# A change to a kernel

A Trainium2 kernel in raw Bass. Each change is traced through the code before it is run; then its result is given, and at the end why.

## The inputs

From the reference program:

~~~python
kernel_name = 'mk_gnn_preln_d2_gnn_r32_03bb27'
~~~

The reference program's inputs, by name, type and shape:

~~~text
x: float32 [3125, 256]
src: int32 [50000]
dst: int32 [50000]
edge_weight: float32 [50000]
L0_gnn_W: float32 [256, 256]
L0_gnn_b: float32 [256]
L1_gnn_Wq: float32 [256, 256]
L1_gnn_bq: float32 [256]
L1_gnn_Wk: float32 [256, 256]
L1_gnn_bk: float32 [256]
L1_gnn_Wv: float32 [256, 256]
L1_gnn_bv: float32 [256]
L1_gnn_Wskip: float32 [256, 256]
L1_gnn_bskip: float32 [256]
L1_gnn_Wo: float32 [256, 256]
L1_gnn_bo: float32 [256]
L1_gnn_W1: float32 [256, 1024]
L1_gnn_b1: float32 [1024]
L1_gnn_W2: float32 [1024, 256]
L1_gnn_b2: float32 [256]
L1_gnn_g1: float32 [256]
L1_gnn_be1: float32 [256]
L1_gnn_g2: float32 [256]
L1_gnn_be2: float32 [256]
~~~

## The kernel

This version passes the check below. Parts that the changes do not touch are left out, as marked.

~~~python
import concourse.bass as bass
from concourse import mybir
from concourse.alu_op_type import AluOpType as ALU
from contextlib import ExitStack
def gnn_two_layers(nc, a, out):
    f32, bf16, i32 = mybir.dt.float32, mybir.dt.bfloat16, mybir.dt.int32
    ACT = mybir.ActivationFunctionType
    AX = mybir.AxisListType
    P = 128
    N, D = a["x"].shape
    E = a["src"].shape[0]
    NT = -(-N // P)
# ... lines 13 to 15 left out
    T = -(-(-(-E // P) + NT) // (2 * CT)) * 2 * CT
    C = T // CT
# ... lines 18 to 20 left out
    TP = T // TG
# ... lines 22 to 24 left out
    FK = F // P
    DK = D // P
    AW = D + H
# ... lines 28 to 38 left out
    brk_rep = scratch("brk_rep", (T, H, 2 * P), f32)
    run_lin = scratch("run_lin", (2, T), f32)
    key_lin = scratch("key_lin", (T * P + P,), f32)
    brk_lin = scratch("brk_lin", (T * P + P,), f32)
    loc_lin = scratch("loc_lin", (T * P,), bf16)
    nt_lin = scratch("nt_lin", (T,), i32)
    sup_tab = scratch("sup_tab", (NT * P, D), f32)
    kv_tab = scratch("kv_tab", (NT * P, 2 * D), f32)
    x2_tab = scratch("x2_tab", (NT * P, D), f32)
    ctx = ExitStack()
    with ctx:
# ... lines 50 to 53 left out
        BIGR = sb("big_region", [P, 2 * CT * 2 * D])
        Xs = BIGR[:, 0:NT * D].rearrange("p (n d) -> p n d", d=D)
# ... lines 56 to 73 left out
        row = {}
        for k in ("bs", "bo", "b2", "g1", "be1", "g2", "be2"):
            row[k] = BIGR[:, o:o + D]
# ... lines 77 to 101 left out
        Hn, HT, SO = prep([2, D]), prep([2, D]), prep([2, 2 * D])
# ... lines 103 to 105 left out
        AB = prep([4, P])
# ... lines 107 to 117 left out
        ACC = sb("node_sums", [P, NT, AW])
        QHM = sb("queries", [P, NT, 2 * D], bf16)
        R = sb("edge_rows", [P, G4, 4, AW])
        A = sb("edge_to_node", [P, 2, 4, P])
        OT = sb("node_to_edge", [P, 2, 4, P], bf16)
# ... lines 123 to 126 left out
        src_e = sb("src_e", [P, T], i32)
        loc_e = sb("loc_e", [P, T])
        w_e = sb("w_e", [P, T])
        SRC = sb("chunk_src", [P, 2, CT], i32)
        LOC = sb("chunk_loc", [P, 2, CT])
# ... lines 132 to 135 left out
        run_f = sb("run_f", [H, T])
        run_b = sb("run_b", [H, T])
        run_br = sb("run_br", [H, T])
# ... lines 139 to 144 left out
        nt_row = sb("nt_row", [1, T], i32)
# ... lines 146 to 152 left out
        epsc = sb("epsc", [P, 1])
# ... lines 154 to 164 left out
        ST = sb("ln_stats", [P, NT, 6])
        MV = sb("ln_mv", [P, NT, 2])
        RS = sb("ln_rs", [P, NT])
        SD = sb("ln_sd", [P, NT])
        NM = sb("ln_nm", [P, NT])
        row["b0"], row["bq"] = sb("row_b0", [P, D]), sb("row_bq", [P, D])
        row_kv = sb("row_kv", [P, 2 * D])
        b1c = sb("b1c", [P, FK])
        c_d = sb("c_d", [H, 4])
# ... lines 174 to 179 stand in the diff
                eng.wait_ge(s, v)
        spare = {}
        def ge_alone(eng, s, v):
            if isinstance(v, int):
                ge(eng, s, v)
# ... lines 185 to 188 left out
            eng.wait_ge(S["consts"], 11)
            eng.wait_ge(s, spare[eng.engine])
        def held(eng, v):
            return v if isinstance(v, int) else eng.snap(v)
        def each_node_tile(eng, step):
            step(0, 0, 0)
            step(1, 1, 0)
            step(2, 0, 1)
            step(3, 1, 1)
            with eng.Fori(2, NT // 2) as i:
                step(2 * i, 0, i)
                step(2 * i + 1, 1, i)
            step(NT - 1, 0, NT // 2)
        def each_chunk(eng, step):
            step(0, 0)
            step(0, 1)
            with eng.Fori(1, C // 2) as i:
                step(i, 0)
                step(i, 1)
        def rows_done(eng, c, k):
            ge_alone(eng, S["r_ready" if k < 2 else "r_ready_2"], 2 * c + k % 2 + 1)
        def each_l1_step(eng, step):
            step(0, 0, True, 0)
            step(0, 1, True, 1)
            step(1, 0, True, 2)
            with eng.Fori(1, C // 2 - 1) as i:
                step(i, 1, True, 3)
                step(i + 1, 0, True, 3)
            step(C // 2 - 1, 1, True, 3)
            step(C // 2, 0, False, 3)
        def before(i, par):
            return (i, 0) if par else (i - 1, 1)
        def each_step(eng, parts):
            least, most = min(l for l, _ in parts), max(l for l, _ in parts)
            first, last = 3, NT - 1 - most
            last -= (last - first + 1) % 2
            def fixed(n):
                for lead, part in parts:
                    m = n + lead
                    if 0 <= m < NT:
                        part(m, m % 2, m // 2)
            for n in range(-most, first):
                fixed(n)
            with eng.Fori(first // 2, (last + 1) // 2) as i:
                for u in range(2):
                    for lead, part in parts:
                        k = first % 2 + u + lead
                        part(2 * i + k, k % 2, i + k // 2)
            for n in range(last + 1, NT - least):
                fixed(n)
        def node(t, n):
            return t[:, bass.ds(n, 1), :].rearrange("p a d -> p (a d)")
        def dma_load(eng, dst, src, s):
            eng.dma_start(dst, src).then_inc(s, 16)
        def flat(t):
            return t.rearrange("a b -> (a b)")
        def w_view(w):
# ... lines 246 to 254 stand in the diff
            max_moved last_f carry_f max_f carry_b max_b
            df_ready ex_ready c_diff c_exp c_sel_r cs_ready acc_scaled
            ob_ready ab_ready a1_ready r_ready r_ready_2 rden_ready ag_done ag_added cs_done
            fin_w den_ready f_h f_hb f_att f_pt f_hT f_skip f_sa f_sapt f_saT f_wo f_y f_st f_sd f_t
            f_z f_zb f_zpt f_zT f_ff1 f_relu f_ff2 f_y2 f_st2 f_sd2 f_t2 f_xb f_out
            """.split()
        S = {n: sem(n) for n in names}
# ... lines 262 to 287 left out
        @block.sync
        def _(sp):
            load = lambda dst, src, s: dma_load(sp, dst, src, s)
            load(dst_i[0:125, :], a["dst"].rearrange("(p n) -> p n", p=125), S["dst_in"])
            sp.wait_ge(S["zeroed"], 1)
# ... lines 293 to 302 stand in the diff
            with nc.allow_non_contiguous_dma(reason="one column per 128 biases, 4 KiB in all"):
                load(b1c[:, :], a["L1_gnn_b1"].rearrange("(m p) -> p m", p=P), S["fin_w"])
            def store_support(n, par, i):
                first = held(sp, n * P)
                sp.wait_ge(S["ln_so"], n + 1)
                sp.dma_start(sup_tab[bass.ds(first, P), :], SO[:, par, 0:D]).then_inc(so_stored[par], 16)
            each_node_tile(sp, store_support)
# ... lines 310 to 312 left out
            sp.dma_start(brk_lin[T * P:T * P + 1].rearrange("(a n) -> a n", a=1), edge_c[:, 1:2]
# ... lines 314 to 322 left out
            for v in range(2):
                for k in range(TG):
                    with nc.allow_non_contiguous_dma(reason="one number per edge tile"):
                        sp.dma_start(run_lin[v, k * TP:(k + 1) * TP].rearrange("(p n) -> p n", n=1),
                                       run2[0:TP, v, k:k + 1]).then_inc(S["breaks"], 16)
# ... lines 328 to 335 stand in the diff
                sp.dma_start(kv_tab[bass.ds(first, P), :], SO[:, par, :]).then_inc(kv_stored[par], 16)
            each_node_tile(sp, store_kv)
            sp.wait_ge(S["breaks"], REP_STORED)
            sp.wait_ge(kv_stored[0], 16 * (NT // 2 + 1))
            sp.wait_ge(kv_stored[1], 16 * (NT // 2))
            def load_chunk(i, par):
# ... lines 342 to 345 left out
                sp.dma_start(LB[:, par, :], loc_lin[bass.ds(first, CE)].partition_broadcast(P)
# ... lines 347 to 350 left out
                sp.dma_start(BRK[:, par, :], brk_rep.rearrange("t h j -> (t h) j")[bass.ds(first, P), :]
# ... lines 352 to 356 left out
            for k, n in (("bs", "bskip"), ("bo", "bo"), ("b2", "b2"), ("g1", "g1"), ("be1", "be1"),
                         ("g2", "g2"), ("be2", "be2")):
                load(row[k][:, :], a["L1_gnn_" + n].partition_broadcast(P), S["fin_w"])
            load(WS, w_view(a["L1_gnn_Wskip"]), S["fin_w"])
            load(WO, w_view(a["L1_gnn_Wo"]), S["fin_w"])
            load(W1, w_view(a["L1_gnn_W1"]), S["fin_w"])
            load(W2, w_view(a["L1_gnn_W2"]), S["fin_w"])
# ... lines 364 to 366 left out
            def load_x2(n, par, i):
                first = held(sp, n * P)
                ge(sp, S["f_h"], n - 1)
                sp.dma_start(fin["x2"][:, par, :], x2_tab[bass.ds(first, P), :]).then_inc(x2_in[par], 16)
            def load_xo(n, par, i):
                first = held(sp, n * P)
                ge(sp, S["f_out"], n - 1)
                sp.dma_start(fin["xo"][:, par, :], x2_tab[bass.ds(first, P), :]).then_inc(xo_in[par], 16)
            def store_out(n, par, i):
                first = held(sp, n * P)
                sp.wait_ge(S["f_out"], n + 1)
                if isinstance(n, int) and n == NT - 1:
                    sp.dma_start(out[NFULL * P:N, :], fin["out"][0:NREST, par, :]).then_inc(out_stored[par], 16)
                else:
                    sp.dma_start(out[bass.ds(first, P), :], fin["out"][:, par, :]).then_inc(out_stored[par], 16)
# ... lines 382 to 385 left out
        def _(pool):
            g = nc.gpsimd
            g.memset(Xs[:, NFULL, :], 0.0).then_inc(S["zeroed"], 1)
            g.memset(zpad[:, :], 0).then_inc(S["consts"], 1)
            g.memset(ident[:, :], 0.0).then_inc(S["consts"], 1)
            g.iota(iota_j[:, :], [[1, P]], base=0, channel_multiplier=0,
                   allow_small_or_imprecise_dtypes=True).then_inc(S["consts"], 1)
            g.iota(iota_p[:, :], [[0, 1]], base=0, channel_multiplier=1,
                   allow_small_or_imprecise_dtypes=True).then_inc(S["consts"], 1)
            g.iota(iota_t[:, :], [[TP, TG]], base=0, channel_multiplier=1,
                   allow_small_or_imprecise_dtypes=True).then_inc(S["consts"], 1)
            g.memset(ones[:, :], 1.0).then_inc(S["consts"], 1)
            g.memset(epsc[:, :], EPS).then_inc(S["consts"], 1)
            g.memset(edge_c[:, 0:1], -1.0).then_inc(S["consts"], 1)
            g.memset(edge_c[:, 1:2], -BIG).then_inc(S["consts"], 1)
            g.memset(below[:, :], -BIG).then_inc(S["consts"], 1)
            pool.wait_ge(S["consts"], 2)
            g.affine_select(out=ident[:, :], in_=ident[:, :], compare_op=ALU.not_equal, fill=1.0, base=0,
                            pattern=[[-1, P]], channel_multiplier=1).then_inc(S["consts"], 1)
            pool.wait_ge(S["consts"], 11)
            for dst, src, z in ((src_pad, a["src"], zpad[:, :]), (dst_pad, a["dst"], zpad[:, :]),
                                (w_pad, a["edge_weight"], zpad[:, :].bitcast(f32))):
# ... lines 408 to 414 stand in the diff
                for k in range(TG):
                    pool.indirect_dma_start(dst[0:TP, k, :], None, flat(src).rearrange("(a n) -> a n", a=1),
                                            bass.IndirectOffsetOnAxis(e0_i[0:TP, k:k + 1], 1)
                                            ).then_inc(S["rows_gathered"], 16)
            for k in range(TG):
# ... lines 420 to 435 left out
            def gather_support(i, par):
                c = 2 * i + par
                pool.wait_ge(S["staged0"], 3 * c + 1)
                for j in range(CT):
                    ge_alone(pool, S["l0_mm"], CT * (c - 1) + j + 1)
                    pool.indirect_dma_start(G0[:, j, :], None, sup_tab,
# ... lines 442 to 452 stand in the diff
                pool.wait_ge(S["ex_ready"], c + 1)
                j = par * CT + 4 * k
                g.tensor_tensor(R[:, k, :, 0:D].rearrange("p t (h d) -> p t h d", d=HD),
                                KV[:, j:j + 4, D:2 * D].rearrange("p t (h d) -> p t h d", d=HD),
                                EX[:, par, 4 * k:4 * k + 4, :].unsqueeze(3).to_broadcast([P, 4, H, HD]),
                                ALU.mult).then_inc(S["r_ready_2"], 1)
            def gather_kv(i, par):
                c = 2 * i + par
                later = not (isinstance(i, int) and i == 0)
                pool.wait_ge(S["staged_src"], c + 1)
                for j in range(CT):
                    if later and j % 4 == 0:
                        rows_done(pool, c - 2, j // 4)
                    pool.indirect_dma_start(KV[:, par * CT + j, :], None, kv_tab,
                                            bass.IndirectOffsetOnAxis(SRC[:, par, j:j + 1], 0)
                                            ).then_inc(landed[(par * CT + j) // 2], 16)
# ... lines 469 to 474 stand in the diff
            with pool.Fori(2, C // 2) as i:
                gather_kv(i, 0)
                gather_kv(i, 1)
            for par in range(2):
                for k in (2, 3):
                    rows(C // 2 - 1, par, k)
            pool.wait_ge(S["fin_w"], 12 * 16)
            pool.wait_ge(S["den_ready"], 2)
            def attention(n, par, i):
                ge(pool, S["f_sa"], n - 1)
                g.tensor_tensor(fin["att"][:, par, :].rearrange("p (h d) -> p h d", d=HD),
                                ACC[:, bass.ds(n, 1), 0:D].rearrange("p a (h d) -> p (a h) d", d=HD),
                                RD[:, bass.ds(n, 1), :].rearrange("p a h -> p (a h)").unsqueeze(2)
                                .to_broadcast([P, H, HD]), ALU.mult).then_inc(S["f_att"], 1)
                pool.wait_ge(S["f_att"], 2 * n + 1)
                g.tensor_tensor(fin["att"][:, par, :], fin["att"][:, par, :], row["bs"][:, :], ALU.add
                                ).then_inc(S["f_att"], 1)
            def rows_and_bias(n, par, i):
                pool.wait_ge(S["f_h"], n + 1)
                ge(pool, S["f_y"], n - 1)
                g.tensor_tensor(fin["hb"][:, par, :], fin["h"][:, par, :], row["bo"][:, :], ALU.add
                                ).then_inc(S["f_hb"], 1)
            def z_and_bias(n, par, i):
                pool.wait_ge(S["f_z"], n + 1)
                ge(pool, S["f_y2"], n - 1)
                g.tensor_tensor(fin["zb"][:, par, :], f1["z"][:, :], row["b2"][:, :], ALU.add
                                ).then_inc(S["f_zb"], 1)
            def x_and_bias(n, par, i):
                pool.wait_ge(xo_in[par], 16 * (i + 1))
                g.tensor_tensor(fin["xo"][:, par, :], fin["xo"][:, par, :], row["be2"][:, :], ALU.add
                                ).then_inc(S["f_xb"], 1)
            each_step(pool, [(2, attention), (-1, x_and_bias), (2, rows_and_bias), (1, z_and_bias)])
# ... lines 507 to 516 stand in the diff
                    ge(act, so_stored[par], 16 * i)
                    A_(SO[:, par, 0:D], ps[2 + par][:, 0:D], ACT.Copy).then_inc(S["ln_so"], 1)
                def split(m):
                    act.wait_ge(S["q_left"], 2 * m + 1)
                    A_(node(QHM, m)[:, 0:D], QF, ACT.Copy).then_inc(S["q_split"], 1)
                    act.wait_ge(S["q_left"], 2 * m + 2)
                    A_(node(QHM, m)[:, D:2 * D], QR, ACT.Copy).then_inc(S["q_split"], 1)
                def step(n, par, i):
                    if not (isinstance(n, int) and n == NT - 1):
                        norm(n + 1, 1 - par)
                    act.wait_ge(S["ln_pt"], before + n + 1)
                    ge(act, S["ln_mm"], before + n - 1)
                    A_(HT[:, par, :], ps[par][:, 0:D], ACT.Copy).then_inc(S["ln_ht"], 1)
                    if not (isinstance(n, int) and n == 0):
                        if copy_out:
# ... lines 532 to 552 stand in the diff
                    act.wait_ge(lb_in[par], 16 * (i + 1))
                ge(act, S["ot_ready"], G)
                A_(OB.rearrange("p t e -> p (t e)"), LB[:, par, 4 * P * k:4 * P * (k + 1)], ACT.Abs,
                   bias=minus_p[:, :]).then_inc(S["ob_ready"], 1)
                act.wait_ge(S["ob_ready"], G + 1)
                ge(act, S["qe_done"], 2 * (G - 1))
                A_(OT[:, k % 2], OB[:, :, :], ACT.Relu, bias=1.0, scale=-1.0).then_inc(S["ot_ready"], 1)
            def edge_to_node(i, par, k):
# ... lines 561 to 564 left out
                for t in range(4):
                    last = A_(AB[:, t, :], iota_j[:, :], ACT.Abs, bias=LOC[:, par, 4 * k + t:4 * k + t + 1])
                last.then_inc(S["ab_ready"], 1)
                act.wait_ge(S["ab_ready"], G + 1)
                ge(act, S["ag_done"], 4 * (G - 1))
                A_(A[:, k % 2], AB[:, :, :], ACT.Relu, bias=1.0, scale=-1.0).then_inc(S["a1_ready"], 1)
            def denominators(i, par, k):
# ... lines 572 to 575 left out
                A_(R[:, k, :, D:AW], EX[:, par, 4 * k:4 * k + 4, :], ACT.Copy).then_inc(S["rden_ready"], 1)
            def l1_step(i, par, has_c, p):
                c = 2 * i + par
                pi, pp = before(i, par)
# ... lines 580 to 588 left out
                if p >= 1:
                    A_(LOC[:, pp, :], loc_e[:, bass.ds((c - 1) * CT, CT)], ACT.Copy, scale=-1.0
                       ).then_inc(S["staged_loc"], 1)
                    edge_to_node(pi, pp, 0)
                    if p >= 2:
                        act.wait_ge(S["c_diff"], 2 * (c - 1))
                        ge(act, S["cs_ready"], c - 2)
                        A_(c_s[:, pp:pp + 1], c_d[:, 2:3], ACT.Exp, scale=SCALE).then_inc(S["c_exp"], 1)
# ... lines 597 to 599 left out
                    A_(EX[:, pp], DF[:, :, :], ACT.Exp, scale=SCALE).then_inc(S["ex_ready"], 1)
# ... lines 601 to 603 left out
                if has_c and not (isinstance(i, int) and c == C - 1):
# ... lines 605 to 612 left out
            def rows_of(n, par, i):
# ... lines 614 to 616 left out
                A_(fin["h"][:, par, :], fin["x2"][:, par, :], ACT.Relu, bias=NM[:, bass.ds(n, 1)],
                   scale=RS[:, bass.ds(n, 1)]).then_inc(S["f_h"], 1)
            def rows_across(n, par, i):
                act.wait_ge(S["f_pt"], n + 1)
                ge(act, S["f_skip"], n)
                A_(f1["hT"][:, :], ps[0][:, 0:D], ACT.Copy).then_inc(S["f_hT"], 1)
            def attention_across(n, par, i):
                act.wait_ge(S["f_sapt"], n + 1)
                ge(act, S["f_wo"], n)
                A_(f1["saT"][:, :], ps[2][:, 0:D], ACT.Copy).then_inc(S["f_saT"], 1)
            def deviation(n, par, i):
                act.wait_ge(S["f_st"], 2 * (n + 1))
                ge(act, S["f_t"], 2 * n)
                A_(fsd[:, 0:1], fmv[:, 0, 1:2], ACT.Sqrt, bias=epsc[:, :]).then_inc(S["f_sd"], 1)
            def z_across(n, par, i):
                act.wait_ge(S["f_zpt"], n + 1)
                ge(act, S["f_ff1"], 2 * (n - 1))
                A_(fin["zT"][:, par, :], ps[4][:, 0:D], ACT.Copy).then_inc(S["f_zT"], 1)
            def relus(part):
                def half(n, par, i):
                    act.wait_ge(S["f_ff1"], 2 * n + part + 1)
                    ge(act, S["f_ff2"], n)
                    for m in range(4 * part, 4 * part + 4):
                        last = A_(F1[:, m, :], ps[5 + part][:, m % 4 * P:(m % 4 + 1) * P], ACT.Relu,
                                  bias=b1c[:, m:m + 1])
                    last.then_inc(S["f_relu"], 1)
                return half
            def deviation2(n, par, i):
                act.wait_ge(S["f_st2"], 2 * (n + 1))
                ge(act, S["f_t2"], 2 * n)
                A_(fsd[:, 1:2], fmv[:, 1, 1:2], ACT.Sqrt, bias=epsc[:, :]).then_inc(S["f_sd2"], 1)
# ... lines 648 to 651 left out
        @block.vector
        def _(dve):
            V = nc.vector
            chained = [0]
            def link(ins):
# ... lines 657 to 675 stand in the diff
                link(V.tensor_scalar(junk[0:125, :], dst_i[0:125, :], float(P * (b + 1)), None, ALU.is_lt,
                                     ALU.add, accum_out=cnt_p[0:125, b:b + 1]))
            V.tensor_scalar(minus_p[:, :], iota_p[:, :], -1.0, None, ALU.mult).then_inc(S["sel_ready"], 1)
            V.memset(TB[:, 0:1], 0.0)
            V.memset(OFF[:, 0:1], 0.0)
# ... lines 681 to 684 left out
            V.tensor_copy(sel_hT[:, :, :], ident[0:H, 0:H].unsqueeze(1).to_broadcast([H, CT, H])
                          ).then_inc(S["sel_ready"], 1)
            dve.wait_ge(S["total"], 1)
            link(V.tensor_copy(OFF[:, 1:NT + 1], ps[4][:, 0:NT]))
            link(V.tensor_tensor(nb[:, :], OFF[:, 1:NT + 1], OFF[:, 0:NT], ALU.subtract))
            link(V.tensor_scalar(nti[:, :], nb[:, :], 1.0 / P, (P - 1.0) / P - 0.5 + 1.0 / 512, ALU.mult, ALU.add))
            link(V.tensor_copy(ntf[:, :], nti[:, :]))
            link(V.tensor_tensor_scan(TB[:, 1:NT + 1], ones[:, 0:NT], ntf[:, :], 0.0, ALU.mult, ALU.add))
            link(V.scalar_tensor_tensor(Dd[:, :], TB[:, 0:NT], -float(P), OFF[:, 0:NT], ALU.mult, ALU.add))
            link(V.tensor_tensor(dD[:, 0:NT - 1], Dd[:, 1:NT], Dd[:, 0:NT - 1], ALU.subtract))
            B = [P, TG, NT - 1]
            def over_tiles(v):
                return v.unsqueeze(1).to_broadcast(B)
            link(V.tensor_tensor(ge_, iota_t[:, :].unsqueeze(2).to_broadcast(B), over_tiles(TB[:, 1:NT]), ALU.is_ge))
            link(V.tensor_tensor(ge2, ge_, over_tiles(dD[:, 0:NT - 1]), ALU.mult))
            link(V.tensor_tensor(ge3, ge_, over_tiles(nb[:, 1:NT]), ALU.mult))
# ... lines 701 to 703 left out
            link(V.scalar_tensor_tensor(s4["E0"][:, :], iota_t[:, :], float(P), s4["DD"][:, :], ALU.mult, ALU.add))
            link(V.scalar_tensor_tensor(s4["LEN"][:, :], s4["EE"][:, :], OFF[:, 1:2], s4["E0"][:, :],
                                        ALU.add, ALU.subtract))
            link(V.tensor_scalar(bk_i[:, :], s4["BK"][:, :], 1.0, None, ALU.mult))
            link(V.tensor_scalar(s4["B1"][:, :], s4["BK"][:, :], float(P), 1.0, ALU.mult, ALU.add))
# ... lines 709 to 715 stand in the diff
                                 over_edges(s4["LEN"]), ALU.is_lt))
            dve.wait_ge(S["rows_gathered"], 3 * TG * 16)
            V.scalar_tensor_tensor(key1[0:TP], dst_r[0:TP], 1.0, live[0:TP], ALU.add, ALU.mult
                                   ).then_inc(S["keys_ready"], 1)
            dve.wait_ge(S["keys_ready"], 1)
            link(V.tensor_tensor(loc_m[0:TP], key1[0:TP], over_edges(s4["B1"]), ALU.subtract))
            V.tensor_copy(loc_b[0:TP], loc_m[0:TP]).then_inc(S["keys_ready"], 1)
            V.tensor_copy(src_f[0:TP], src_r[0:TP]).then_inc(S["tr_in"], 1)
            dve.wait_ge(S["tr_out"], 1)
            V.tensor_copy(loc_e[:, :], ps[5][:, 0:T])
# ... lines 726 to 732 stand in the diff
                dve.load(regs, nt_row[0:1, bass.ds(first, 4)])
                return [dve.snap(r, min_val=0, max_val=NT - 1) for r in regs]
            def stage0(i, par):
                c = 2 * i + par
                cols = bass.ds(c * CT, CT)
# ... lines 738 to 740 left out
            def weights(i, par, k):
                c = 2 * i + par
                ge(dve, S["l0_mm"], CT * c + 4 * (k - 1))
                for t in range(4):
                    j = 4 * k + t
                    last = V.tensor_scalar(A[:, k % 2, t, :], iota_j[:, :], LOC[:, par, j:j + 1],
                                           WGT[:, par, j:j + 1], ALU.is_equal, ALU.mult)
                last.then_inc(S["onehot0"], 1)
            def sums0(i, par):
                c = 2 * i + par
                dve.wait_ge(S["staged0"], 3 * c + 3)
                if not (isinstance(i, int) and i == C // 2 - 1 and par):
                    stage0(i + par, 1 - par)
                weights(i, par, 0)
                for k in range(G4):
# ... lines 756 to 758 left out
                    for t in range(4):
                        n = c * CT + 4 * k + t
                        dve.wait_ge(S["l0_mm"], n + 1)
                        ge(dve, S["l0_added"], n)
                        s_ = ACC[:, bass.ds(nt[t], 1), 0:D].rearrange("p a d -> p (a d)")
                        V.tensor_tensor(s_, ps[t][:, 0:D], s_, ALU.add).then_inc(S["l0_added"], 1)
# ... lines 765 to 768 left out
            V.tensor_scalar(brk[0:TP], brk[0:TP], -BIG, None, ALU.mult).then_inc(S["brk_ready"], 1)
# ... lines 770 to 772 left out
            V.tensor_reduce(run2[0:TP, 0, :], brk[0:TP], AX.X, ALU.min)
            V.tensor_reduce(run2[0:TP, 1, :], brk_next[0:TP], AX.X, ALU.min).then_inc(S["next_ready"], 1)
            with dve.Fori(1, C // 2 - 1) as i:
                sums0(i, 0)
                sums0(i, 1)
# ... lines 778 to 790 stand in the diff
                V.tensor_tensor(QF, ps[2 + par][:, 0:D], row["bq"][:, :], ALU.add).then_inc(S["q_left"], 1)
                ge(dve, kv_stored[par], 16 * i)
                V.tensor_tensor(SO[:, par, :], ps[4 + par][:, :], row_kv[:, :], ALU.add).then_inc(S["ln_so"], 1)
                dve.wait_ge(S["q_split"], 2 * n + 1)
                V.tensor_tensor(QR, QF, node(QHM, n)[:, 0:D], ALU.subtract).then_inc(S["q_left"], 1)
                dve.wait_ge(S["q_split"], 2 * n + 2)
                V.tensor_tensor(node(QLO, n), QR, node(QHM, n)[:, D:2 * D], ALU.subtract)
            dve.wait_ge(S["breaks"], RUN_IN)
            each_node_tile(dve, biases)
            V.tensor_copy(run_br[:, :], run_b[:, ::-1]).then_inc(S["sel_ready"], 1)
            def stage_src(i, par):
                V.tensor_copy(SRC[:, par, :], src_e[:, bass.ds((2 * i + par) * CT, CT)]).then_inc(S["staged_src"], 1)
            def products(i, par, u):
# ... lines 804 to 807 left out
                V.tensor_tensor(PR[u % 2], KV[:, par * CT + 2 * u:par * CT + 2 * u + 2, 0:D],
                                ps[u % 2][:, :].rearrange("p (t d) -> p t d", d=D), ALU.mult
# ... lines 810 to 823 left out
            def forward_1(i, par, part):
                c = 2 * i + par
                if part == 0:
# ... lines 827 to 829 left out
                else:
                    dve.wait_ge(S["last_f"], 2 * c + 1)
                    V.tensor_scalar(ends[:, 0, :], sel_t[:, :], F1s[:, P - 1:P], None, ALU.mult
                                    ).then_inc(S["last_f"], 1)
            def forward_2(i, par, carried):
# ... lines 835 to 838 left out
                V.tensor_tensor_scan(cf[:, par, :], run_f[:, bass.ds(c * CT, CT)], ps[3][0:H, 128:128 + CT],
                                     first, ALU.add, ALU.max).then_inc(S["carry_f"], 1)
            def pick_start(k, at_, done, before_, part):
                if part == 0:
                    V.tensor_tensor(pick[:, k, :], ps[3][:, at_:at_ + CT], sel_t[:, :], ALU.mult).then_inc(done, 1)
# ... lines 844 to 846 left out
            def forward_3(i, par, part):
                c = 2 * i + par
                if part == 0:
                    dve.wait_ge(S["max_moved"], 6 * c + 3)
                if part < 2:
                    pick_start(0, 160, S["max_f"], 5 * c, part)
                    return
                dve.wait_ge(S["max_f"], 5 * c + part)
                if part == 2:
                    scan(F2s, BRK[:, par, 0:P], ps[2][:, 0:P], start[:, 0:1], False).then_inc(S["max_f"], 1)
                elif part == 3:
                    scan(B1s, BRK[:, par, P:2 * P], F2s, -BIG, True).then_inc(S["max_f"], 1)
                else:
                    V.tensor_scalar(ends[:, 1, :], sel_t[:, :], B1s[:, 0:1], None, ALU.mult).then_inc(S["max_f"], 1)
            def backward_2(i, par):
# ... lines 862 to 864 left out
                V.tensor_tensor_scan(cb[:, par, 0:CT][:, ::-1], run_br[:, bass.ds(T - (c + 1) * CT, CT)],
                                     ps[3][0:H, 192:192 + CT][:, ::-1], -BIG, ALU.add, ALU.max
                                     ).then_inc(S["carry_b"], 1)
            def backward_3(i, par, part):
                c = 2 * i + par
                if part == 0:
                    dve.wait_ge(S["max_moved"], 6 * c + 5)
                if part < 2:
                    pick_start(1, 224, S["max_b"], 3 * c, part)
# ... lines 874 to 876 left out
            def carry(i, par, part):
                c = 2 * i + par
                if part == 0:
# ... lines 880 to 882 left out
                else:
                    dve.wait_ge(S["c_diff"], 2 * c - 1)
                    ge(dve, S["c_exp"], c - 1)
                    V.scalar_tensor_tensor(c_d[:, 2:3], BRK[0:H, par, 0:1], 0.0, c_d[:, 0:1], ALU.is_equal, ALU.mult
                                           ).then_inc(S["c_diff"], 1)
            def carry_diag(i, par):
                c = 2 * i + par
                dve.wait_ge(S["c_exp"], c)
                V.scalar_tensor_tensor(c_diag[:, par, :], ident[0:H, 0:H], c_s[:, par:par + 1], ident[0:H, 0:H],
                                       ALU.mult, ALU.subtract).then_inc(S["cs_ready"], 1)
# ... lines 893 to 898 left out
            def rows(i, par, k):
# ... lines 900 to 903 left out
                V.tensor_tensor(R[:, k, :, 0:D].rearrange("p t (h d) -> p t h d", d=HD),
                                KV[:, j:j + 4, D:2 * D].rearrange("p t (h d) -> p t h d", d=HD),
                                EX[:, par, 4 * k:4 * k + 4, :].unsqueeze(3).to_broadcast([P, 4, H, HD]),
                                ALU.mult).then_inc(S["r_ready"], 1)
            def rescale(i, par):
# ... lines 909 to 912 left out
                s_ = ACC[:, bass.ds(nt, 1), 0:D].rearrange("p a (h d) -> p (a h) d", d=HD)
                V.scalar_tensor_tensor(s_, ps[2][:, 256:256 + H].unsqueeze(2).to_broadcast([P, H, HD]), 1.0, s_,
                                       ALU.add, ALU.mult).then_inc(S["acc_scaled"], 1)
                d_ = ACC[:, bass.ds(nt, 1), D:AW].rearrange("p a h -> p (a h)")
                V.scalar_tensor_tensor(d_, ps[2][:, 256:256 + H], 1.0, d_, ALU.add, ALU.mult).then_inc(S["acc_scaled"], 1)
            def add(i, par, k, ts):
# ... lines 919 to 923 left out
                for t in ts:
# ... lines 925 to 927 left out
                    s_ = ACC[:, bass.ds(nt_of[t], 1), :].rearrange("p a d -> p (a d)")
                    V.tensor_tensor(s_, ps[4 + t][:, 0:AW], s_, ALU.add).then_inc(S["ag_added"], 1)
            nt_of = [0] * 4
            def l1_step(i, par, has_c, p):
                pi, pp = before(i, par)
# ... lines 933 to 941 left out
                def y(f, *args):
                    if p >= 1:
                        f(pi, pp, *args)
                def z(f, *args):
                    if p >= 2:
                        f(pi, pp, *args)
                if has_c and not (isinstance(i, int) and 2 * i + par == C - 1):
                    stage_src(i + par, 1 - par)
                m(0), y(forward_1, 0), a(0, 2), y(forward_1, 1), l(0), a(0, 3)
                if has_c:
                    first_loc(i, par)
                y(forward_2, p >= 2), m(1), a(1, 0), y(forward_3, 0), l(1), y(forward_3, 1), a(1, 1)
                y(forward_3, 2), m(2), y(forward_3, 3), a(1, 2), y(forward_3, 4), l(2), a(1, 3)
                y(backward_2), m(3), a(2, 0), y(backward_3, 0), l(3), y(backward_3, 1), a(2, 1)
# ... lines 956 to 962 stand in the diff
            add(C // 2 - 1, 1, 0, [2, 3])
            for k in range(1, G4):
                add(C // 2 - 1, 1, k, range(4))
            def stats(k, src, ready, st, sd_used):
                def part(n, par, i):
                    dve.wait_ge(ready, n + 1)
                    ge(dve, sd_used, n)
                    V.bn_stats(fst[:, k, :], fin[src][:, par, :]).then_inc(st, 1)
                    ge_alone(dve, st, 2 * n + 1)
                    V.bn_aggr(fmv[:, k, :], fst[:, k, :]).then_inc(st, 1)
                return part
# ... lines 974 to 989 left out
            def norm1(n, par, i):
                dve.wait_ge(S["f_sd"], n + 1)
                V.reciprocal(frs[:, 0:1], fsd[:, 0:1]).then_inc(S["f_t"], 1)
                V.scalar_tensor_tensor(f1["t"][:, :], fin["y"][:, par, :], fmv[:, 0, 0:1], row["g1"][:, :],
                                       ALU.subtract, ALU.mult).then_inc(S["f_t"], 1)
# ... lines 995 to 997 left out
                V.scalar_tensor_tensor(f1["z"][:, :], f1["t"][:, :], frs[:, 0:1], row["be1"][:, :],
                                       ALU.mult, ALU.add).then_inc(S["f_z"], 1)
            def norm2(n, par, i):
                dve.wait_ge(S["f_sd2"], n + 1)
                V.reciprocal(frs[:, 1:2], fsd[:, 1:2]).then_inc(S["f_t2"], 1)
                V.scalar_tensor_tensor(f1["t2"][:, :], fin["y2"][:, par, :], fmv[:, 1, 0:1], row["g2"][:, :],
                                       ALU.subtract, ALU.mult).then_inc(S["f_t2"], 1)
# ... lines 1005 to 1007 left out
                V.scalar_tensor_tensor(fin["out"][:, par, :], f1["t2"][:, :], frs[:, 1:2], fin["xo"][:, par, :],
                                       ALU.mult, ALU.add).then_inc(S["f_out"], 1)
            dve.wait_ge(S["ag_added"], T)
            V.tensor_scalar(RD[:, :, :], ACC[:, :, D:AW], 1e-16, None, ALU.add).then_inc(S["den_ready"], 1)
            dve.wait_ge(S["den_ready"], 1)
            V.reciprocal(RD[:, :, :], RD[:, :, :]).then_inc(S["den_ready"], 1)
# ... lines 1014 to 1017 left out
        def _(pe):
            mm, tr = nc.tensor.matmul, nc.tensor.transpose
            pe.wait_ge(S["consts"], 11)
            pe.wait_ge(S["chain"], NT)
            mm(ps[4][:, 0:NT], ones[0:125, :], cnt_p[0:125, :], start=True, stop=True).then_inc(S["total"], 1)
            def node_products(before, products):
                def product(m, par):
                    pe.wait_ge(S["ln_ht"], before + m + 1)
                    ge(pe, S["ln_so"], before + m - 1)
                    for bank, w, width in products:
                        for k in range(DK):
                            last = mm(ps[bank + par][:, 0:width], HT[:, par, k * P:(k + 1) * P], w[:, k, :],
                                      start=(k == 0), stop=(k == DK - 1))
                    last.then_inc(S["ln_mm"], 1)
                def step(n, par, i):
                    pe.wait_ge(S["ln_h"], before + n + 1)
                    ge(pe, S["ln_ht"], before + n - 1)
                    for k in range(DK):
                        last = tr(ps[par][:, k * P:(k + 1) * P], Hn[:, par, k * P:(k + 1) * P], ident[:, :])
                    last.then_inc(S["ln_pt"], 1)
                    if not (isinstance(n, int) and n == 0):
                        product(n - 1, 1 - par)
                each_node_tile(pe, step)
                product(NT - 1, 0)
            pe.wait_ge(S["w0_in"], 16)
            node_products(0, [(2, W0, D)])
            pe.wait_ge(S["tr_in"], 1)
            for bank, t_ in ((5, loc_m), (6, src_f), (7, w_r.bitcast(f32))):
                for k in range(TG):
                    last = tr(ps[bank][:, k * TP:(k + 1) * TP], t_[0:TP, k, :], ident[0:TP, 0:TP])
            last.then_inc(S["tr_out"], 1)
            pe.wait_ge(S["ln_so"], NT)
            def sums0(i, par):
                c = 2 * i + par
                for j in range(CT):
                    n = CT * c + j
                    if j % 4 == 0:
                        pe.wait_ge(S["onehot0"], G4 * c + j // 4 + 1)
                    if j % 2 == 0:
                        pe.wait_ge(landed[j // 2], 32 * (c + 1))
                    ge(pe, S["l0_added"], n - 3)
# ... lines 1059 to 1065 stand in the diff
            regs = [pe.alloc_register(f"pe_nt{k}") for k in range(4)]
            nt_of = [0] * 4
            def queries(i, par, u):
                c = 2 * i + par
                k = u // 2
                if u % 2 == 0:
                    pe.load(regs, nt_row[0:1, bass.ds(c * CT + 4 * k, 4)])
# ... lines 1073 to 1075 left out
                for t in range(2):
                    e = 2 * (u % 2) + t
                    parts = (node(QHM, nt_of[e])[:, 0:D], node(QHM, nt_of[e])[:, D:2 * D], node(QLO, nt_of[e]))
                    for x, part in enumerate(parts):
                        last = mm(ps[u % 2][:, t * D:(t + 1) * D], OT[:, k % 2, e, :], part,
                                  start=(x == 0), stop=(x == 2))
                last.then_inc(S["qe_done"], 1)
# ... lines 1083 to 1124 left out
            def l1_step(i, par, has_c, p):
                c = 2 * i + par
                pi, pp = before(i, par)
# ... lines 1128 to 1154 left out
                has_next = has_c and not (isinstance(i, int) and c == C - 1)
# ... lines 1156 to 1169 left out
            def across(bank, t_, s_):
                for k in range(DK):
                    last = tr(ps[bank][:, k * P:(k + 1) * P], t_[:, k * P:(k + 1) * P], ident[:, :])
                last.then_inc(s_, 1)
            def times(bank, tT, w, s_):
                for k in range(DK):
                    last = mm(ps[bank][:, 0:D], tT[:, k * P:(k + 1) * P], w[:, k, :], start=(k == 0), stop=(k == DK - 1))
                last.then_inc(s_, 1)
# ... lines 1178 to 1197 left out
            def up(part):
                def half(n, par, i):
                    pe.wait_ge(S["f_zT"], n + 1)
                    ge(pe, S["f_relu"], 2 * (n - 1) + part + 1)
                    for m in range(4 * part, 4 * part + 4):
                        for k in range(DK):
                            last = mm(ps[5 + part][:, m % 4 * P:(m % 4 + 1) * P], W1[:, k, m * P:(m + 1) * P],
                                      fin["zT"][:, par, k * P:(k + 1) * P], start=(k == 0), stop=(k == DK - 1))
                    last.then_inc(S["f_ff1"], 1)
                return half
            def down(part):
                def half(n, par, i):
                    if part == 0:
                        ge(pe, S["f_y2"], n)
                    pe.wait_ge(S["f_relu"], 2 * n + part + 1)
                    for m in range(4 * part, 4 * part + 4):
                        last = mm(ps[7][:, 0:D], F1[:, m, :], W2[:, m, :], start=(m == 0), stop=(m == FK - 1))
                    if part:
                        last.then_inc(S["f_ff2"], 1)
                return half
            pe.wait_ge(S["fin_w"], 12 * 16)
            pe.wait_ge(S["ag_added"], T)
# ... lines 1220 to 1237 left out
~~~

## The check

Each version is built for the chip and then run in the instruction-level simulator with its race detector on. The run must end, and the outputs must be finite and agree with the reference within bounds. A version can fail by a data race, a semaphore race, a deadlock, NaN or inf, wrong values, a read of memory that it has not written, or a refusal by the build. The simulator fills memory that was never written with NaN and refuses most reads of bytes that still belong to an earlier tile. The race detector takes semaphore waits and drains, with what follows from them, as order. Queue order serves between TensorE's matmuls and transposes, except in the row-tile case below; on another engine it does not order a compute instruction's write after an earlier compute instruction's read, whatever the distance. It also counts as data races, when nothing orders them, two engines on one PSUM bank and 32-partition quadrant, reads included; two matmuls from different row tiles of one tiling mode into one bank and quadrant; and two Pool instructions in which different Q7 cores both read or both write the same 16 partitions, the cores being counted from each operand's start partition. A wait on an engine's compute instruction covers its earlier compute instructions. Most reads of SBUF or PSUM bytes last written under another tensor's name are refused, padding included.

## Change 1, to the kernel above

~~~diff
--- before.py
+++ after.py
@@ -174,6 +174,7 @@
         c_s = sb("c_s", [H, 2])
         c_sel = sb("c_sel", [H, 2, P])
         c_diag = sb("c_diag", [H, 2, H])
+        LN_PARTS = (slice(0, 5), slice(5, NT))
         ps = [ctx.enter_context(nc.psum_tensor(f"ps{i}", [P, 512], f32)) for i in range(8)]
         def ge(eng, s, v):
             if not (isinstance(v, int) and v <= 0):
@@ -246,9 +247,9 @@
             return w.rearrange("(k p) n -> p k n", p=P)
         def tiles_of(lin, first):
             return lin[first:first + T * P].rearrange("(g p j) -> p g j", g=TG, j=P)
-        names = """consts zeroed x_in dst_in w0_in rows_in pads_in total chain rows_gathered
+        names = """consts zeroed x_in dst_in w0_in b0_in rows_in pads_in total chain rows_gathered
             e0_ready keys_ready prepared breaks brk_ready next_ready sel_ready
-            tr_in tr_out edges_ready x2_ready x2_stored acc_clear
+            tr_in tr_out edges_ready acc_set x2_stored acc_clear
             stat stats_ready sd_ready ln_ready ln_h ln_pt ln_ht ln_mm ln_so
             q_left q_split staged0 onehot0 l0_mm l0_added
             staged_src staged_loc ot_ready qe_done prod_done logit_pairs
@@ -293,10 +294,10 @@
             load(Xs[:, 0:NFULL, :], a["x"][0:NFULL * P, :].rearrange("(n p) d -> p n d", p=P), S["x_in"])
             load(Xs[0:NREST, NFULL, :], a["x"][NFULL * P:N, :], S["x_in"])
             load(W0, w_view(a["L0_gnn_W"]), S["w0_in"])
+            load(row["b0"][:, :], a["L0_gnn_b"].partition_broadcast(P), S["b0_in"])
             load(WQKV[:, :, 0:D], w_view(a["L1_gnn_Wq"]), S["rows_in"])
             load(WQKV[:, :, D:2 * D], w_view(a["L1_gnn_Wk"]), S["rows_in"])
             load(WQKV[:, :, 2 * D:3 * D], w_view(a["L1_gnn_Wv"]), S["rows_in"])
-            load(row["b0"][:, :], a["L0_gnn_b"].partition_broadcast(P), S["rows_in"])
             load(row["bq"][:, :], a["L1_gnn_bq"].partition_broadcast(P), S["rows_in"])
             load(row_kv[:, 0:D], a["L1_gnn_bk"].partition_broadcast(P), S["rows_in"])
             load(row_kv[:, D:2 * D], a["L1_gnn_bv"].partition_broadcast(P), S["rows_in"])
@@ -328,8 +329,8 @@
             sp.wait_ge(S["breaks"], RUN_STORED)
             sp.dma_start(run_f[:, :], run_lin[0, :].partition_broadcast(H)).then_inc(S["breaks"], 16)
             sp.dma_start(run_b[:, :], run_lin[1, :].partition_broadcast(H)).then_inc(S["breaks"], 16)
-            sp.wait_ge(S["x2_ready"], 2)
-            sp.dma_start(x2_tab.rearrange("(n p) d -> p n d", p=P), Xs).then_inc(S["x2_stored"], 16)
+            sp.wait_ge(S["l0_added"], T)
+            sp.dma_start(x2_tab.rearrange("(n p) d -> p n d", p=P), ACC[:, :, 0:D]).then_inc(S["x2_stored"], 16)
             def store_kv(n, par, i):
                 first = held(sp, n * P)
                 sp.wait_ge(S["ln_so"], NT + n + 1)
@@ -408,7 +409,6 @@
                 pool.dma_start(flat(dst)[0:E].rearrange("(p n) -> p n", p=125),
                                src.rearrange("(p n) -> p n", p=125)).then_inc(S["pads_in"], 16)
                 pool.dma_start(flat(dst)[E:EPAD].rearrange("(p n) -> p n", p=1), z).then_inc(S["pads_in"], 16)
-            g.memset(ACC[:, :, :], 0.0).then_inc(S["acc_clear"], 1)
             pool.wait_ge(S["pads_in"], 6 * 16)
             pool.wait_ge(S["e0_ready"], 1)
             for dst, src in ((dst_r, dst_pad), (src_r, src_pad), (w_r, w_pad)):
@@ -442,11 +442,8 @@
                                             bass.IndirectOffsetOnAxis(SRC[:, par, j:j + 1], 0)
                                             ).then_inc(landed[j // 2], 16)
             each_chunk(pool, gather_support)
-            pool.wait_ge(S["x2_ready"], 2)
-            g.memset(ACC[:, :, :], 0.0).then_inc(S["acc_clear"], 1)
             pool.wait_ge(kv_stored[0], 16 * (NT // 2 + 1))
             pool.wait_ge(kv_stored[1], 16 * (NT // 2))
-            pool.wait_ge(S["x2_stored"], 16)
             def rows(i, par, k):
                 c = 2 * i + par
                 ge(pool, S["ag_done"], CT * (c - 1) + 4 * (k + 1))
@@ -469,6 +466,9 @@
                     if later and j in (3, 7):
                         rows(i - 1, par, 2 + j // 4)
             gather_kv(0, 0)
+            pool.wait_ge(S["x2_stored"], 16)
+            pool.wait_ge(S["ln_h"], 2 * NT)
+            g.memset(ACC[:, :, :], 0.0).then_inc(S["acc_clear"], 1)
             gather_kv(0, 1)
             gather_kv(1, 0)
             gather_kv(1, 1)
@@ -507,10 +507,14 @@
         @block.scalar
         def _(act):
             A_ = nc.scalar.activation
-            def node_acts(before, copy_out):
+            def node_acts(before, rows, copy_out):
+                def deviations(k):
+                    act.wait_ge(S["stats_ready"], 2 * (before // NT) + k + 1)
+                    A_(SD[:, LN_PARTS[k]], MV[:, LN_PARTS[k], 1], ACT.Sqrt, bias=epsc[:, :]).then_inc(S["sd_ready"], 1)
+                    act.wait_ge(S["ln_ready"], 4 * (before // NT) + 2 * (k + 1))
                 def norm(n, par):
                     ge(act, S["ln_pt"], before + n - 1)
-                    A_(Hn[:, par, :], node(Xs, n), ACT.Relu, bias=NM[:, bass.ds(n, 1)],
+                    A_(Hn[:, par, :], node(rows, n), ACT.Relu, bias=NM[:, bass.ds(n, 1)],
                        scale=RS[:, bass.ds(n, 1)]).then_inc(S["ln_h"], 1)
                 def evac(m, par, i):
                     act.wait_ge(S["ln_mm"], m + 1)
@@ -532,21 +536,20 @@
                             evac(n - 1, 1 - par, i if par else i - 1)
                         else:
                             split(n - 1)
+                def step_and_deviations(n, par, i):
+                    step(n, par, i)
+                    if isinstance(n, int) and n == 1:
+                        deviations(1)
+                deviations(0)
                 norm(0, 0)
-                each_node_tile(act, step)
+                each_node_tile(act, step_and_deviations)
                 if copy_out:
                     evac(NT - 1, 0, NT // 2)
                 else:
                     split(NT - 1)
             act.wait_ge(S["consts"], 11)
-            act.wait_ge(S["stats_ready"], 1)
-            A_(SD[:, :], MV[:, :, 1], ACT.Sqrt, bias=epsc[:, :]).then_inc(S["sd_ready"], 1)
-            act.wait_ge(S["ln_ready"], 2)
-            node_acts(0, True)
-            act.wait_ge(S["stats_ready"], 2)
-            A_(SD[:, :], MV[:, :, 1], ACT.Sqrt, bias=epsc[:, :]).then_inc(S["sd_ready"], 1)
-            act.wait_ge(S["ln_ready"], 4)
-            node_acts(NT, False)
+            node_acts(0, Xs, True)
+            node_acts(NT, ACC[:, :, 0:D], False)
             def node_to_edge(i, par, k):
                 G = G4 * (2 * i + par) + k
                 if k == 0:
@@ -657,19 +660,20 @@
                 chained[0] += 1
                 ins.then_inc(S["chain"], 1)
                 dve.wait_ge(S["chain"], chained[0])
-            def layer_norm_stats(before):
-                with dve.Fori(0, NT) as n:
-                    V.bn_stats(node(ST, n), node(Xs, n)).then_inc(S["stat"], 1)
-                dve.wait_ge(S["stat"], (before + 1) * NT)
-                for n in range(NT):
-                    last = V.bn_aggr(MV[:, n, :], ST[:, n, :])
-                last.then_inc(S["stats_ready"], 1)
-                dve.wait_ge(S["sd_ready"], before + 1)
-                dve.wait_ge(S["stats_ready"], before + 1)
-                V.reciprocal(RS[:, :], SD[:, :]).then_inc(S["ln_ready"], 1)
-                dve.wait_ge(S["ln_ready"], 2 * before + 1)
-                V.scalar_tensor_tensor(NM[:, :], MV[:, :, 0], -1.0, RS[:, :], ALU.mult, ALU.mult
-                                       ).then_inc(S["ln_ready"], 1)
+            def layer_norm_stats(before, rows):
+                for k, part in enumerate(LN_PARTS):
+                    for n in range(part.start, part.stop):
+                        V.bn_stats(ST[:, n, :], rows[:, n, :]).then_inc(S["stat"], 1)
+                    dve.wait_ge(S["stat"], before * NT + part.stop)
+                    for n in range(part.start, part.stop):
+                        last = V.bn_aggr(MV[:, n, :], ST[:, n, :])
+                    last.then_inc(S["stats_ready"], 1)
+                    dve.wait_ge(S["sd_ready"], 2 * before + k + 1)
+                    dve.wait_ge(S["stats_ready"], 2 * before + k + 1)
+                    V.reciprocal(RS[:, part], SD[:, part]).then_inc(S["ln_ready"], 1)
+                    dve.wait_ge(S["ln_ready"], 4 * before + 2 * k + 1)
+                    V.scalar_tensor_tensor(NM[:, part], MV[:, part, 0], -1.0, RS[:, part], ALU.mult, ALU.mult
+                                           ).then_inc(S["ln_ready"], 1)
             dve.wait_ge(S["consts"], 11)
             dve.wait_ge(S["dst_in"], 16)
             for b in range(NT):
@@ -709,7 +713,10 @@
             link(V.tensor_scalar(e0_i[:, :], s4["E0"][:, :], float(E), None, ALU.min))
             V.memset(junk[:, 0:1], 0.0).then_inc(S["e0_ready"], 1)
             dve.wait_ge(S["x_in"], 32)
-            layer_norm_stats(0)
+            layer_norm_stats(0, Xs)
+            dve.wait_ge(S["b0_in"], 16)
+            V.tensor_tensor(ACC[:, :, 0:D], Xs, row["b0"][:, :].unsqueeze(1).to_broadcast([P, NT, D]), ALU.add
+                            ).then_inc(S["acc_set"], 1)
             def over_edges(v):
                 return v[0:TP, :].unsqueeze(2).to_broadcast([TP, TG, P])
             link(V.tensor_tensor(live[0:TP], iota_j[0:TP, :].unsqueeze(1).to_broadcast([TP, TG, P]),
@@ -726,7 +733,7 @@
             V.tensor_copy(src_e[:, :], ps[6][:, 0:T])
             V.tensor_copy(w_e[:, :], ps[7][:, 0:T]).then_inc(S["edges_ready"], 1)
             dve.wait_ge(S["edges_ready"], 1)
-            dve.wait_ge(S["acc_clear"], 1)
+            dve.wait_ge(S["acc_set"], 1)
             dve.wait_ge(S["prepared"], NT_IN)
             regs = [dve.alloc_register(f"dve_nt{k}") for k in range(4)]
             def node_tiles(first):
@@ -778,13 +785,8 @@
             sums0(C // 2 - 1, 0)
             sums0(C // 2 - 1, 1)
             dve.wait_ge(S["l0_added"], T)
-            V.tensor_tensor(Xs, Xs, ACC[:, :, 0:D], ALU.add).then_inc(S["x2_ready"], 1)
-            dve.wait_ge(S["x2_ready"], 1)
-            dve.wait_ge(S["rows_in"], 7 * 16)
-            V.tensor_tensor(Xs, Xs, row["b0"][:, :].unsqueeze(1).to_broadcast([P, NT, D]), ALU.add
-                            ).then_inc(S["x2_ready"], 1)
-            dve.wait_ge(S["x2_ready"], 2)
-            layer_norm_stats(1)
+            layer_norm_stats(1, ACC[:, :, 0:D])
+            dve.wait_ge(S["rows_in"], 6 * 16)
             def biases(n, par, i):
                 dve.wait_ge(S["ln_mm"], NT + n + 1)
                 ge(dve, S["q_split"], 2 * n)
@@ -956,7 +958,7 @@
                 y(backward_3, 2), z(carry, 0), m(4), z(carry, 1), a(2, 2), l(4), a(2, 3), y(minus_max)
                 m(5), a(3, 0), y(rows, 0), z(carry_diag), a(3, 1), l(5), a(3, 2), y(rows, 1), a(3, 3)
                 m(6), z(rescale), l(6), y(add, 0, [0]), m(7), y(add, 0, [1]), l(7)
-            dve.wait_ge(S["acc_clear"], 2)
+            dve.wait_ge(S["acc_clear"], 1)
             dve.wait_ge(S["sel_ready"], 5)
             stage_src(0, 0)
             each_l1_step(dve, l1_step)
@@ -1059,7 +1061,7 @@
                     mm(ps[j % 4][:, 0:D], A[:, j // 4 % 2, j % 4, :], G0[:, j, :], start=True, stop=True
                        ).then_inc(S["l0_mm"], 1)
             each_chunk(pe, sums0)
-            pe.wait_ge(S["rows_in"], 7 * 16)
+            pe.wait_ge(S["rows_in"], 6 * 16)
             pe.wait_ge(S["l0_added"], T)
             node_products(NT, [(2, WQKV[:, :, 0:D], D), (4, WQKV[:, :, D:3 * D], 2 * D)])
             pe.wait_ge(S["ln_so"], 2 * NT)
~~~

### Trace

1. Hunks in the diff's order.
- `LN_PARTS = (slice(0, 5), slice(5, NT))`: splits the NT node tiles into two groups for the LayerNorm statistics.
- Names: `b0_in` and `acc_set` are new, `x2_ready` goes.
- Sync loads: `row["b0"]` moves up and signals `b0_in`. `rows_in` loses one load.
- Sync x2 store: the source becomes `ACC[:, :, 0:D]`, and the wait becomes `l0_added >= T`.
- Pool: the early `memset(ACC)` goes.
- Pool: the second memset, with the `x2_ready` wait before it and the `x2_stored` wait after it, leaves its old place.
- Pool: the memset returns after `gather_kv(0, 0)`, behind `x2_stored` and `ln_h >= 2 * NT`.
- Scalar: `node_acts` takes `rows`. `deviations(k)` runs for k = 0 before `norm(0, 0)` and for k = 1 after step 1.
- Vector: `layer_norm_stats` runs in two parts, with new counts on `stat`, `stats_ready`, `sd_ready` and `ln_ready`.
- Vector: ACC is set to Xs + b0, the `acc_set` wait is added, the x2 additions go, and `rows_in` is awaited at 96 after the statistics.
- Vector: the wait before layer 1 becomes `acc_clear >= 1`.
- Tensor: `rows_in` is awaited at 96.

2. Bias loads. `rows_in` now gets three WQKV loads, bq, bk and bv, which is 6 × 16 = 96, matching both waits. The `b0` row has its own semaphore, awaited at 16 before the only printed Vector read. This closes.

3. ACC start value. Is `Xs` complete when it is added? Pool zeroes tile NFULL and increments `zeroed`. Sync waits for that before the x loads, and Vector waits `x_in >= 32`, the two loads in full. Columns D:AW of ACC are unwritten at that point, but `sums0`, the x2 store and the statistics touch only 0:D. The later full memset fills D:AW. The first `sums0` addition reads ACC after `dve.wait_ge(S["acc_set"], 1)`, which supplies the wait that the Trainium skill (the VectorE page) says a same-engine read-after-write needs. This closes.

4. x2 store. `l0_added` is raised once per edge tile, T in all, so the wait at T covers every addition. The source is SBUF with partitions in dim 0, and the destination walk is as before. The store reads ACC while Vector and Scalar also only read it. The memset that follows waits `x2_stored >= 16`. This closes.

5. Statistics counts, layer 0 (`before` = 0 on both sides).
- Part 0: `stat` 5, `stats_ready` 1, `sd_ready` 1, `ln_ready` 1 then 2. Scalar waits `stats_ready` 1 and `ln_ready` 2.
- Part 1: `stat` NT, `stats_ready` 2, `sd_ready` 2, `ln_ready` 3 then 4. Scalar waits 2 and 4.

The counts agree. Could Scalar's norms use tiles of part 1 too early? `deviations(1)` comes after step 1, when norms 0, 1 and 2 have been issued. Norm 5 is issued in step 4, after it. RS and NM columns 0:5 are read while 5:NT are written, so the bytes are disjoint.

6. Does the layer 0 placement of `deviations(1)` wait on anything that Vector supplies after part 1? Step 0 issues `norm(1)`, waits `ln_pt` 1 and copies HT. Step 1 issues `norm(2)`, waits `ln_pt` 2, copies HT, then runs `evac(0)`, which waits `ln_mm` 1. Those come from TensorE, whose `node_products` waits on `ln_h`, `ln_ht`, `ln_so` and `w0_in`. Its earlier waits, `consts` and `chain >= NT`, are met before the statistics. `evac` itself increments `ln_so`. No Vector instruction after part 1 is needed, so layer 0 proceeds.

7. The same walk for layer 1, where `copy_out` is False. Vector calls `layer_norm_stats(1, ACC[:, :, 0:D])`.
- Part 0: `stat` NT + 5, `stats_ready` 3, then a wait for `sd_ready` 3. Scalar's `deviations(0)` waits `stats_ready` 2·1 + 0 + 1 = 3 and raises `sd_ready` to 3. `ln_ready` reaches 6, which Scalar waits for. Scalar then issues norm 0.
- Vector goes on to part 1: `stats_ready` reaches 4, then `dve.wait_ge(S["sd_ready"], 2 * before + k + 1)` waits for 4.

8. Who raises `sd_ready` to 4? Scalar's `deviations(1)`, issued only after `step(1, 1, 0)` returns. That step issues `norm(2)`, waits `ln_pt` NT + 2, copies HT and, n being 1 and `copy_out` False, calls `split(n - 1)` = `split(0)`. Its first line is `act.wait_ge(S["q_left"], 2 * m + 1)`, so `q_left >= 1`.

9. Who raises `q_left`? The printed increments are in `biases`: `V.tensor_tensor(QF, ps[2 + par]..., row["bq"]...).then_inc(S["q_left"], 1)` and the QR subtraction. `biases` runs by `each_node_tile(dve, biases)`, which stands after `layer_norm_stats(1, ...)`, the `rows_in` wait and the `breaks` wait on the same Vector stream. Vector is stopped inside part 1 at `sd_ready >= 4`.

10. Could another increment open either wait? `sd_ready` stands at 2 after layer 0 and 3 after `deviations(0)`, and no other printed line raises it. `q_left` is 0 until `biases(0)`. The cycle is Vector waiting for `sd_ready` 4, Scalar waiting for `q_left` 1, and Vector having to pass its wait to issue the increment. TensorE can finish its transposes and products for tile 0, and that frees neither. The old code finished all the statistics before any `split`, so it had no such cycle. It is closed on every schedule.

11. The moved memset. `gather_kv(0, 0)` begins with `pool.wait_ge(S["staged_src"], c + 1)`, which is 1. The first printed increment is Vector's `stage_src(0, 0)`, which follows `dve.wait_ge(S["acc_clear"], 1)`. The only remaining `acc_clear` increment is the memset placed after `gather_kv(0, 0)` on Pool. Pool would wait for Vector and Vector for Pool. This is a second certain cycle, later in the run than the first.

12. Would the memset's own ordering hold? `ln_h >= 2 * NT` covers Scalar's ACC reads, and through `ln_ready` 8 the `bn_stats` reads. `x2_stored` covers the DMA. KV aliases the region of Xs by its likely definition, which is left out. The `kv_stored` waits stand before the first gather, and layer 1 no longer reads Xs. No race appears here.

13. Are there races before the first stop? Layer 1 rewrites ST, MV, RS and NM after `l0_added` T. TensorE issues its first layer 0 edge matmul only after `ln_so` NT, so layer 0's norms are complete by then, and Vector's own later awaited instructions cover its earlier reads. Nothing printed shows a race or an unwritten read ahead of the stop.

14. Weighing. The forecast is a hang. First met is the cycle between Scalar's `split(0)` on `q_left` and Vector's second statistics part on `sd_ready` 4, at the start of the layer 1 projections. The `staged_src` / `acc_clear` cycle between Pool and Vector stands behind it. Both hold on every schedule, and the operands, counts and layer 0 ordering otherwise close.

Verdict before the run: it deadlocks (chance of passing: 2 in 100).

### Result

The version deadlocked.

~~~text
DeadlockException: Deadlock detected!
simulate(): machine quiescent with 8 timeline(s) still parked — deadlock:
  Core 0: DVE waits for ACT, ACT waits for DVE.
  The program has branches, so an instruction said to be still to come may never run.
  Core 0: DVE is stuck at I-4120 (EventSemaphore, just before kernel.py:673): sd_ready (Sem126) is 3 and must be >= 4. ACT I-1528 (Activation, kernel.py:513) would add 1, but comes 2 instructions after I-1524, where ACT is stuck.
  Core 0: ACT is stuck at I-1524 (Activation, kernel.py:525): q_left (Sem133) is 0 and must be >= 1. DVE I-4127 (TensorTensor, kernel.py:793) would add 1, but comes 4 instructions after I-4120, where DVE is stuck; 13 more instructions would add to it.
  Core 0: PE is stuck at I-7049 (EventSemaphore, just before kernel.py:1038): ln_h (Sem128) is 28 and must be >= 29. ACT I-1531 (Activation, kernel.py:517) would add 1, but comes 4 instructions after I-1524, where ACT is stuck; 3 more instructions would add to it.
  Core 0: PL is stuck at I-855 (EventSemaphore, just before kernel.py:463): kv_stored0 (Sem198) is 0 and must be >= 208. SP I-135 (DMACopy, kernel.py:337) would add 16, but SP is stuck at it; 3 more instructions would add to it.
  Core 0: SP is stuck at I-135 (DMACopy, kernel.py:337): ln_so (Sem132) is 25 and must be >= 26. DVE I-4128 (TensorTensor, kernel.py:795) would add 1, but comes 5 instructions after I-4120, where DVE is stuck; 6 more instructions would add to it.
~~~

## Trying a fix

Steps 7 to 10 found it: DVE wants `sd_ready` 4 from `deviations(1)`, while ACT wants `q_left` 1 in `split(0)`. Running `deviations(1)` after step 0 breaks the cycle. Step 11's `staged_src` / `acc_clear` cycle is mended too, by issuing `stage_src(0, 0)` before the `acc_clear` wait.

~~~diff
--- before.py
+++ after.py
@@ -539,5 +539,5 @@
                 def step_and_deviations(n, par, i):
                     step(n, par, i)
-                    if isinstance(n, int) and n == 1:
+                    if isinstance(n, int) and n == 0:
                         deviations(1)
                 deviations(0)
@@ -959,7 +959,7 @@
                 m(5), a(3, 0), y(rows, 0), z(carry_diag), a(3, 1), l(5), a(3, 2), y(rows, 1), a(3, 3)
                 m(6), z(rescale), l(6), y(add, 0, [0]), m(7), y(add, 0, [1]), l(7)
-            dve.wait_ge(S["acc_clear"], 1)
             dve.wait_ge(S["sel_ready"], 5)
             stage_src(0, 0)
+            dve.wait_ge(S["acc_clear"], 1)
             each_l1_step(dve, l1_step)
             add(C // 2 - 1, 1, 0, [2, 3])
~~~

Step 0 calls neither `evac` nor `split`, so `sd_ready` 4 no longer depends on `biases`. `stage_src` touches no ACC bytes, and `l0_added` T covers the layer 0 gathers' reads of SRC. ACC updates still follow the memset, and no count changes. The risk left is a wait or alias in left-out lines that relied on the old memset order; that is likely small. Chance of passing: 87 in 100.

The patched version passed the check.

The pass confirms that both cycles are gone: the patch cures them and keeps the two-part statistics, the early ACC start value and the memset behind `gather_kv(0, 0)`. No run tested either hunk alone, and the patched version was not run on a chip. It gives up some overlap: Scalar now waits for the second statistics part before step 1, in layer 0 too, where the old place was not at fault.

## Why change 1 failed

Each engine runs its stream in order, so two waits whose only increments stand behind each other can never open. The rule comes from the code and the message. Before the change, Scalar's single Sqrt and both `ln_ready` increments came before any `split`, and the second memset stood ahead of `gather_kv(0, 0)`, so neither cycle existed. A chip would hang on the same semaphore waits (not run).

The trace in hindsight. The forecast was right. Steps 8 and 9 decided it, with the counts in step 7. The cycle of step 11 was not reached in the failing run, because Pool was parked earlier, on `kv_stored[0]`. The printed code supports it, and the patched version does not have it, since `stage_src(0, 0)` is issued before the `acc_clear` wait. Step 12 guesses at what KV aliases, since its definition is left out, and the verdict does not rest on that guess. The pass of the patched version answers in the simulator the doubt, stated with the patch, about left-out lines that relied on the old memset order.

To carry over. When one engine's preparation step is split and its second half is placed inside another engine's pipelined loop, check for every mode of the loop body that nothing ahead of that half waits on work the first engine issues only after the whole preparation. When a clear is moved behind a gather, check that the gather's trigger is not issued after the wait for that clear.
